# A change to a kernel

A Trainium2 kernel in raw Bass. Each change is traced through the code before it is run; then its result is given, and at the end why.

## The inputs

From the reference program:

~~~python
kernel_name = 'mk_flamingo_gated_d4_seqx_r4_3864b2'
~~~

The reference program's inputs, by name, type and shape:

~~~text
x: float32 [8, 256, 512]
ctx_2048: float32 [8, 256, 512]
g_xattn: float32 [4]
g_ffn: float32 [4]
L0_xattn_w: float32 [512]
L0_xattn_u: float32 [512]
L0_ffn_w_gate_up: float32 [2816, 512]
L0_ffn_w_down: float32 [512, 1408]
L0_ffn_norm_weight: float32 [512]
L1_xattn_Wq: float32 [512, 512]
L1_xattn_Wg: float32 [512, 512]
L1_xattn_bg: float32 [512]
L1_xattn_Wkv: float32 [1024, 512]
L1_xattn_Wo: float32 [512, 512]
L1_ffn_ln_gamma: float32 [512]
L1_ffn_ln_beta: float32 [512]
L1_ffn_spline_bases: float32 [64, 8, 16]
L1_ffn_spline_slopes: float32 [64, 8, 16]
L1_ffn_output_scale: float32 [64]
L2_xattn_time_decay: float32 [512]
L2_xattn_time_first: float32 [512]
L2_ffn_router_w: float32 [8, 512]
L2_ffn_down_w: float32 [8, 16, 512]
L2_ffn_up_w: float32 [8, 512, 16]
L3_xattn_decay: float32 []
L3_xattn_W_in: float32 [512, 512]
L3_xattn_b_in: float32 [512]
L3_xattn_W_out: float32 [512, 512]
L3_xattn_b_out: float32 [512]
L3_xattn_gamma: float32 [512]
L3_xattn_beta: float32 [512]
L3_ffn_Wq: float32 [512, 512]
L3_ffn_keys: float32 [4, 128, 2, 64]
L3_ffn_e_down: float32 [4096, 512]
L3_ffn_e_up: float32 [4096, 512]
~~~

## The kernel

This version passes the check below. Parts that the changes do not touch are left out, as marked.

~~~python
from contextlib import ExitStack
import concourse.bass as bass
from concourse import mybir
ALU = mybir.AluOpType
ACT = mybir.ActivationFunctionType
F32 = mybir.dt.float32
BF16 = mybir.dt.bfloat16
F32R = mybir.dt.float32r
U32 = mybir.dt.uint32
AX = mybir.AxisListType
P = 128
B, T, D = 8, 256, 512
N = B * T
NT = N // P
DC = D // P
TB = T // P
# ... lines 17 to 32 left out
        self.sems, self.before = [], Phase.last
    def sb(self, name, shape, dt=F32):
        return self.ctx.enter_context(self.nc.sbuf_tensor(f"{self.name}_{name}", shape, dt))
# ... lines 36 to 98 left out
def wkv_phase(nc, R, A, name, gate, w_name, u_name, KV=None, rows_dram=None, raw=None, wu=None):
    ph = Phase(nc, name)
    first = KV is not None
    X, ident, tg, stats = R["X"], R["ident"], R["tg"], R["stats"]
    HD = 32
    SHIFT, CAP = 20.0, 62.0
    GT = NT // 4 if first else NT
    NG = NT // GT
    m, var, rstd, w1, w2, nm = (ph.sb(n, [P, NT]) for n in ("m", "var", "rstd", "w1", "w2", "nm"))
    root = w2 if first else ph.sb("root", [P, NT])
    w, u = wu or (ph.sb("w", [P, DC]), ph.sb("u", [P, DC]))
    a, eu, kb, lam, ntg = (ph.sb(n, [P, DC]) for n in ("a", "eu", "kb", "lam", "ntg"))
    V = [ph.sb(f"V{k}", [P, DC, T]) for k in range(3)]
# ... lines 112 to 118 stand in the diff
    wu_in, v_in = ph.sem("wu_in"), [ph.sem(f"v_in{k}") for k in range(3)]
    step, var_ready, lnv_ready, rooted, nm_ready = (ph.sem(n) for n in ("step", "var", "lnv", "rooted", "nm"))
    made, w_min, w_ready, u_ready, edge = (ph.sem(n) for n in ("made", "w_min", "w_ready", "u_ready", "edge"))
    xn_ready, turned, ek_ready, ev_ready, q_ready, p_ready = (ph.sem(n) for n in ("xn", "turned", "ek", "ev", "q", "p"))
    den_ready, s_ready, p0_ready, ln_ready, r_ready = (ph.sem(n) for n in ("den", "s", "p0", "ln", "r"))
    t_ready, m_ready, y_ready, yT_ready, x_ready = (ph.sem(n) for n in ("t", "mr", "y", "yT", "x"))
    own = not first
    if own:
        rowsum, part = ph.sb("rowsum", [P, NT]), ph.sb("part", [P, 1])
        dev = [ph.sb(f"dev{j}", [P, D], BF16) for j in range(TB)]
        part_made, mean_ready, dev_ready = ph.sem("part"), ph.sem("mean"), ph.sem("dev")
# ... lines 130 to 132 left out
    if first:
        g = ph.sb("g", [P, 8])
        W, LT, tio = ph.sb("W", [P, DC, 2 * D]), ph.sb("LT", [P, DC, T]), ph.sb("tio", [P, T])
        E = [ph.sb(f"E{h}", [P, DC, T]) for h in range(2)]
# ... lines 137 to 148 left out
        zeroed, gated, filled, kc_ready, kb_ready, E_ready, EV_ready = (
            ph.sem(n) for n in ("zeroed", "gated", "filled", "kc", "kb_c", "E", "EV"))
# ... lines 151 to 161 left out
    def _(sp):
        ctxT = A["ctxT"].rearrange("(c p) n -> p c n", p=P)
        def load_v(b):
            sp.dma_start(V[b % 3][:, :, :], ctxT[:, :, b * T:(b + 1) * T]).then_inc(v_in[b % 3], 16)
# ... lines 166 to 206 left out
        for b in range(3, B + 3):
# ... lines 208 to 214 left out
            sp.wait_ge(s_ready, b - 2)
# ... lines 216 to 225 left out
    def _(pe):
        ph.tidy(pe)
        def turn(b):
            pe.wait_ge(xn_ready, b + 1)
            if b >= KS:
                pe.wait_ge(kc_ready if first else ek_ready, b + 1 - KS)
            for c in range(DC):
                for j in range(TB):
                    last = pe.transpose(k_ps[b % KS][:, c, j * P:(j + 1) * P], xn[b % 2][:, j, c * P:(c + 1) * P], ident[:, :])
            last.then_inc(turned, 1)
        def turn_back(b):
            pe.wait_ge(y_ready, b + 1)
            for j in range(TB):
                if b and first:
                    pe.wait_ge(x_ready, TB * (b - 1) + j + 1)
# ... lines 241 to 246 left out
                last.then_inc(yT_ready, 1)
        def begin_x(b):
            for j in range(TB):
                if b:
                    pe.wait_ge(x_ready, TB * (b - 1) + j + 1)
                pe.matmul(y_ps[j][:, :, :].rearrange("p c n -> p (c n)"), lhsT=ident[:, :], rhs=X[:, TB * b + j, :],
                          start=True, stop=False)
        def project_k(b, j):
            if j == 0:
                pe.wait_ge(v_in[b % 3], 16 * (b // 3 + 1))
            if b:
                pe.wait_ge(sk_ready, 2 * (b - 1) + j + 1)
            for c in range(DC):
                last = pe.matmul(kp_ps[j][:, :], lhsT=V[b % 3][:, c, j * P:(j + 1) * P], rhs=W[:, c, 0:D],
                                 start=(c == 0), stop=(c == DC - 1))
            last.then_inc(kp_ready, 1)
        def project_v(b, j):
            if 2 * b + j:
                pe.wait_ge(sv_ready, 2 * b + j)
            for c in range(DC):
                last = pe.matmul(vp_ps[:, :], lhsT=V[b % 3][:, c, j * P:(j + 1) * P], rhs=W[:, c, D:2 * D],
# ... lines 268 to 333 left out
    def _(act):
        def roots(k):
            sl = slice(k * GT, (k + 1) * GT)
# ... lines 337 to 340 left out
        def normalise(b):
            if b % (GT // TB) == 0:
                act.wait_ge(nm_ready, b // (GT // TB) + 1)
            if b >= 2:
                act.wait_ge(turned, b - 1)
            for j in range(TB):
                t = TB * b + j
                last = act.activation(xn[b % 2][:, j, :], X[:, t, :], ACT.Identity, bias=nm[:, t:t + 1], scale=rstd[:, t:t + 1])
            last.then_inc(xn_ready, 1)
        def weigh(b):
            h = b % 2
            if b >= 2:
                act.wait_ge(q_ready, b - 1)
                act.wait_ge(ev_ready, b - 1)
                if not first:
                    act.wait_ge(den_ready, b - 1)
            if first:
                act.wait_ge(kb_ready, b + 1)
                act.activation(ek[h][:, :, :], ek[h][:, :, :], ACT.Exp, bias=kb[:, 0:1]).then_inc(ek_ready, 1)
                act.activation(E[h][:, :, :], E[h][:, :, :], ACT.Exp, bias=kb[:, 0:1]).then_inc(E_ready, 1)
            else:
                act.wait_ge(turned, b + 1)
                for c in range(DC):
                    last = act.activation(ek[h][:, c, :], k_ps[b % KS][:, c, :], ACT.Exp, bias=kb[:, c:c + 1])
                last.then_inc(ek_ready, 1)
        def first_column(b):
            act.wait_ge(v_in[b % 3], 16 * (b // 3 + 1))
            if b:
                act.wait_ge(s_ready, b)
# ... lines 370 to 379 stand in the diff
        def keep_x(b):
            for j in range(TB):
                t = TB * b + j
                act.wait_ge(yT_ready, t + 1)
                whole = y_ps[j][:, :, :].rearrange("p c n -> p (c n)")
                if b < B - 1:
                    act.activation(X[:, t, :], whole, ACT.Copy, accum_out=rowsum[:, t:t + 1]).then_inc(x_ready, 1)
                else:
                    act.activation(X[:, t, :], whole, ACT.Copy).then_inc(x_ready, 1)
        def deviate(b):
            act.wait_ge(mean_ready, b + 1)
            for j in range(TB):
                t = TB * b + j
                if b:
                    act.wait_ge(dev_ready, t + 1 - TB)
# ... lines 395 to 420 left out
        def keep(b, k):
            act.wait_ge(S_ready, 2 * b + k + 1)
            for n in range(P // HD):
                d = slice(n * HD, (n + 1) * HD)
# ... lines 425 to 496 left out
    def _(pool):
        if first:
            pool.memset(ident[:, :], 0.0).then_inc(zeroed, 1)
            pool.iota(tio[:, :], pattern=[[1, T]], base=0, channel_multiplier=0, allow_small_or_imprecise_dtypes=True).then_inc(edge, 1)
            pool.wait_ge(zeroed, 1)
            pool.affine_select(out=ident[:, :], in_=ident[:, :], compare_op=ALU.not_equal, fill=1.0, base=0,
                               pattern=[[-1, P]], channel_multiplier=1).then_inc(zeroed, 1)
            pool.memset(R["ones"][:, :], 1.0)
            pool.memset(R["magic"][:, 0:1], MAGIC)
            pool.memset(R["magic"][:, 1:2], -MAGIC)
# ... lines 507 to 520 stand in the diff
            sl = slice(k * GT, (k + 1) * GT)
            if first:
                dve.wait_ge(x_in[k], 16)
                for t in range(k * GT, (k + 1) * GT):
                    last = dve.bn_stats(stats[:, t, :], X[:, t, :])
                last.then_inc(step, 1)
                n += 1
                dve.wait_ge(step, n)
            n = row_chain(dve, stats[:, sl, :], m[:, sl], var[:, sl], w1[:, sl], w2[:, sl], step, n)
            dve.wait_ge(step, n)
            dve.sem_inc(var_ready, 1)
# ... lines 532 to 538 left out
            dve.scalar_tensor_tensor(nm[:, sl], m[:, sl], -1.0, rstd[:, sl], ALU.mult, ALU.mult).then_inc(nm_ready, 1)
            if own:
                dve.memset(stats[:, sl, 5:6], 0.0)
            return n + 3
        def make_keys(b):
            h = b % 2
            dve.wait_ge(turned, b + 1)
            dve.tensor_tensor(ek[h][:, :, :], k_ps[0][:, :, :], LT[:, :, :], ALU.add).then_inc(kc_ready, 1)
            dve.wait_ge(kc_ready, b + 1)
            if b >= 2:
                dve.wait_ge(s_ready, b - 1)
# ... lines 550 to 573 stand in the diff
            dve.wait_ge(ev_ready, b + 1)
            if b:
                dve.wait_ge(s_ready, b)
            for c in range(DC):
                last = dve.tensor_tensor_scan(p[:, c, 1:T], a[:, c:c + 1].to_broadcast([P, T - 1]), ev[:, c, 0:T - 1],
                                              0.0, ALU.mult, ALU.add)
# ... lines 580 to 596 stand in the diff
                dve.tensor_tensor(s[:, :, :], E[h][:, :, :], p[:, :, :], ALU.add).then_inc(s_ready, 1)
            else:
                for c in range(DC):
                    last = dve.scalar_tensor_tensor(s[:, c, :], ev[:, c, :], eu[:, c:c + 1], p[:, c, :], ALU.mult, ALU.add)
# ... lines 601 to 609 stand in the diff
            dve.wait_ge(m_ready, b + 1)
            dve.scalar_tensor_tensor(y[:, :, :], den[:, :, :], -2.0, y[:, :, :], ALU.add, ALU.mult).then_inc(y_ready, 1)
        def add_to_x(b):
            for j in range(TB):
                t = TB * b + j
                dve.wait_ge(yT_ready, t + 1)
                dve.scalar_tensor_tensor(X[:, t, :], y_ps[j][:, :, :].rearrange("p c n -> p (c n)"),
                                         ntg[:, 0:1], X[:, t, :], ALU.mult, ALU.add).then_inc(x_ready, 1)
            for j in range(TB):
                t = TB * b + j
                dve.wait_ge(x_ready, t + 1)
# ... lines 621 to 643 left out
            at += 2
            dve.wait_ge(step, at)
            make_keys(0)
        else:
            dve.tensor_scalar(kb[:, :], u[:, :], SHIFT + 19.0, 83.0, ALU.max, ALU.min).then_inc(made, 1)
            dve.wait_ge(made, 1)
            dve.tensor_scalar(kb[:, :], kb[:, :], -1.0, 19.0, ALU.mult, ALU.add).then_inc(u_ready, 1)
            dve.tensor_scalar(u[:, :], u[:, :], 83.0, None, ALU.min).then_inc(u_ready, 1)
            dve.tensor_scalar(turner[:, :], ident[:, :], tg[:, gate:gate + 1], -1.0, ALU.mult, ALU.mult).then_inc(turner_made, 1)
            at = row_group(0, 0)
# ... lines 654 to 660 stand in the diff
            dve.tensor_scalar(ntg[:, 0:1], tg[:, gate:gate + 1], -1.0, None, ALU.mult).then_inc(step, 1)
            at += 1
        for i in range(B):
            if first and 0 < i < B - 1:
                make_keys(i + 1)
            sums(i)
            if first:
                context(i, 0)
            ratio(i)
            if first and i:
                add_to_x(i - 1)
            if first:
# ... lines 673 to 680 stand in the diff
        else:
            for t in range(NT - TB, NT):
                dve.wait_ge(x_ready, t + 1)
                dve.bn_stats(stats[:, t, :], X[:, t, :])
    ph.end()
def ternary_phase(nc, R, A, wgu_q, holes, unit, wgu, wd, sums):
    ph = Phase(nc, "ternary")
    F = A["L0_ffn_w_downT"].shape[0]
    FC = F // P
    tot, scale = ph.sb("tot", [P, 2]), ph.sb("scale", [P, 2])
# ... lines 691 to 700 left out
    def _(pe):
        pe.matmul(s_ps[:, :], lhsT=R["ones"][:, :], rhs=sums[:, :], start=True, stop=True).then_inc(added, 1)
        ph.tidy(pe)
    @block.scalar
    def _(act):
# ... lines 706 to 708 left out
        for n, (w, q, _) in enumerate(parts[own:]):
# ... lines 710 to 712 left out
            elif n:
# ... lines 714 to 716 left out
    def _(dve):
# ... lines 718 to 738 left out
        for n in range(own):
# ... lines 740 to 744 left out
            elif n == 1:
# ... lines 746 to 748 left out
def bitnet_phase(nc, R, A, wgu_q, wd_q, unit, hq, Wh, Wl, Wr, bg, gate):
    ph = Phase(nc, "L0f")
    X, identb, tg, stats, magic = R["X"], R["identb"], R["tg"], R["stats"], R["magic"]
# ... lines 752 to 778 left out
    h_turned, hqT_ready, o_ready, x_ready, st_ready = (ph.pair_sem(n) for n in ("h_turned", "hqT", "o", "x", "st"))
# ... lines 780 to 799 left out
    def _(pe):
# ... lines 801 to 827 left out
        def down(n, h):
            pe.wait_ge(hqT_ready, n + 3)
            pe.wait_ge(x_ready, n + 2)
# ... lines 831 to 895 left out
    def _(pool):
# ... lines 897 to 906 left out
        def one(n, h):
            pool.wait_ge(hk_ready, n + 3)
            pool.wait_ge(h_turned, n + 1)
            pool.tensor_tensor(hq[h][:, :], hid[h][:, :], magic[:, 1:2].to_broadcast([P, F]), ALU.add).then_inc(hq_ready, 1)
# ... lines 911 to 923 left out
    def _(dve):
        count_from_two(dve, xn_ready, am_ready, ac_ready, as_ready, xm_ready, hid_ready, hm_ready, hc_ready, hr_ready, hs_ready, hk_ready, x_ready, st_ready)
# ... lines 926 to 1002 left out
        def out(n, h):
            dve.wait_ge(o_ready, n + 3)
            dve.wait_ge(hs_ready, n + 3)
            dve.scalar_tensor_tensor(X[:, n, :], o_ps[:, :], at(s, n, 7), X[:, n, :], ALU.mult, ALU.add).then_inc(x_ready, 1)
        def measure(n, h):
            dve.wait_ge(x_ready, n + 3)
# ... lines 1009 to 1038 left out
def linear_attention_phase(nc, R, A, KV, Wh, Wl, bg, gate, room):
    ph = Phase(nc, "L1x")
    X, ident, tg, stats = R["X"], R["ident"], R["tg"], R["stats"]
    EPS, HD = 1e-6, 32
    CH = 2 * T
# ... lines 1044 to 1057 left out
    g_ps, d_ps, n_ps = ph.ps("g_ps", [P, CH]), ph.ps("d_ps", [P, 2, T]), ph.ps("n_ps", [P, 2, T])
# ... lines 1059 to 1061 left out
    qp_ready, gp_ready, r_ready, e_ready, q_ready, eg_ready = (ph.sem(n) for n in ("qp", "gp", "r", "e", "q", "eg"))
    nd_ready, dn_ready, dp_ready, rd_ready, ag_ready = (ph.sem(n) for n in ("nd", "dn", "dp", "rd", "ag"))
    agh_ready, agl_ready, o_ready, x_ready = (ph.sem(n) for n in ("agh", "agl", "o", "x"))
    block = ph.start()
    def since(eng, sem, value):
        if value > 0:
            eng.wait_ge(sem, value)
    @block.gpsimd
    def _(pool):
# ... lines 1071 to 1073 left out
        for u in range(NU):
            since(pool, nd_ready, DC * (u - 1))
            for b in range(2):
                g = slice((2 * u + b) * DC, (2 * u + b + 1) * DC)
                for n in range(P // HD):
                    d = slice(n * HD, (n + 1) * HD)
                    pool.tensor_copy(kv[u % 2][d, b, :, 0, d], KV[d, g, 0:HD])
                    last = pool.tensor_copy(kv[u % 2][d, b, :, 1, d], KV[d, g, HD:HD + 1].to_broadcast([HD, DC, HD]))
            last.then_inc(kv_ready, 1)
    @block.tensor
    def _(pe):
# ... lines 1085 to 1098 left out
        def attend(s):
            u, o = s // DC, s % DC
            pe.wait_ge(q_ready, s + 1)
# ... lines 1102 to 1104 left out
            for a, out in ((1, d_ps), (0, n_ps)):
                for b in range(2):
                    last = pe.matmul(out[:, b, :], lhsT=kv[u % 2][:, b, o, a, :], rhs=q[s % 2][:, b * T:(b + 1) * T],
                                     start=True, stop=True)
            last.then_inc(nd_ready, 1)
        def put_out(k):
            u, j = k // UT, k % UT
            pe.wait_ge(agl_ready, DC * (u + 1))
            since(pe, x_ready, k - 1)
# ... lines 1114 to 1120 left out
        for s in range(NS):
            u, o = s // DC, s % DC
            pe.wait_ge(xl_ready, UT * (u + 1))
            since(pe, q_ready, s - 1)
# ... lines 1125 to 1135 left out
    def _(act):
# ... lines 1137 to 1141 left out
        def keys(s):
            act.wait_ge(qp_ready, s + 1)
            since(act, q_ready, s - 1)
            act.activation(e[s % 2][:, :], q_ps[s % 2][:, :], ACT.Relu, scale=-1.0).then_inc(r_ready, 1)
            act.wait_ge(r_ready, s + 1)
# ... lines 1147 to 1151 left out
        def sums(s):
            act.wait_ge(nd_ready, s + 1)
            since(act, ag_ready, s - 1)
            act.activation(dn[s % 2][:, :], d_ps[:, :, :].rearrange("p b t -> p (b t)"), ACT.Identity, bias=eps[:, 0:1]).then_inc(dn_ready, 1)
# ... lines 1156 to 1168 left out
        for s in range(NS):
# ... lines 1170 to 1176 left out
            sums(s)
        high_out(NS - 1)
    @block.vector
    def _(dve):
# ... lines 1181 to 1183 left out
        def low_x(k):
            u, j = k // UT, k % UT
            dve.wait_ge(xh_ready, k + 1)
            c = slice(j * P, (j + 1) * P)
            dve.tensor_tensor(xl[u % 2][:, :, c], t_ps[:, :, :], xh[u % 2][:, :, c].bitcast(F32), ALU.subtract).then_inc(xl_ready, 1)
        def queries(s):
            dve.wait_ge(e_ready, s + 1)
            since(dve, nd_ready, s - 1)
            dve.scalar_tensor_tensor(q[s % 2][:, :], q_ps[s % 2][:, :], 0.0, e[s % 2][:, :], ALU.max, ALU.add).then_inc(q_ready, 1)
# ... lines 1193 to 1207 left out
        def add_to_x(k):
            dve.wait_ge(o_ready, k + 1)
            dve.scalar_tensor_tensor(X[:, k, :], o_ps[k % 2][:, :], tg[:, gate:gate + 1], X[:, k, :], ALU.mult, ALU.add).then_inc(x_ready, 1)
        def measure(k):
            dve.wait_ge(x_ready, k + 1)
# ... lines 1213 to 1265 left out
def spline_phase(nc, R, A, gate, mean, tw, tu):
    ph = Phase(nc, "L1f")
    X, ident, ones, tg, stats = R["X"], R["ident"], R["ones"], R["tg"], R["stats"]
# ... lines 1269 to 1289 left out
    rowsum, dev = ph.sb("rowsum", [P, NT]), [ph.sb(f"dev{h}", [P, D], BF16) for h in range(2)]
    mean_ready, dev_ready = ph.sem("mean"), ph.sem("dev")
# ... lines 1292 to 1301 left out
        ph.sem(n) for n in ("nm", "own", "sigs", "xn", "x_turned", "sgT", "scored"))
# ... lines 1303 to 1307 left out
    put_ready, x_ready, st_ready = ph.sem("put"), ph.pair_sem("x"), ph.pair_sem("st")
    C, Wi, Wo = ph.sb("C", [P, NT, D]), ph.sb("Wi", [P, DC, D]), ph.sb("Wo", [P, DC, D])
    K, rr, rt, wc = ph.sb("K", [P, 2]), ph.sb("rr", [P, T]), ph.sb("rt", [P, T]), ph.sb("wc", [P, TB + 1])
# ... lines 1311 to 1315 left out
        ph.sem(n) for n in ("kept", "wsel", "summed", "copied", "turned", "turned_back", "mixed", "mixed_back", "proj"))
# ... lines 1317 to 1319 left out
    def _(sp):
# ... lines 1321 to 1325 left out
        sp.dma_start(TAB[:, SC:SC + 1], A["L1_ffn_output_scale"].unsqueeze(1)).then_inc(tab_in, 16)
# ... lines 1327 to 1418 left out
    def _(act):
# ... lines 1420 to 1459 left out
        for t in range(NT - 1):
            act.wait_ge(x_ready, t + 3)
            act.activation(stats[:, t, 1:5:3], rowsum[:, t:t + 1].to_broadcast([P, 2]), ACT.Copy, scale=1.0 / D).then_inc(mean_ready, 1)
            act.wait_ge(mean_ready, t + 1)
# ... lines 1464 to 1471 left out
    def _(dve):
        count_from_two(dve, x_ready, st_ready)
# ... lines 1474 to 1500 left out
        dve.tensor_tensor(sigs[:, :, :], own[:, :, :], ss[:, 0, :].unsqueeze(2).to_broadcast([P, DC, NTL]), ALU.mult).then_inc(sigs_ready, 1)
# ... lines 1502 to 1505 left out
        for k in range(2):
            s = slice(k * H, (k + 1) * H)
            dve.wait_ge(scored, 2 * (k + 1))
            link(dve.tensor_reduce(CS[:, s, :], ts_ps[k][:, :, :].rearrange("p t (c a) -> p (t c) a", a=SL), AX.X, ALU.add))
            link(dve.scalar_tensor_tensor(CS[:, s, :], CS[:, s, :], 8.0, cio[:, :].unsqueeze(1).to_broadcast([P, H, NCL]), ALU.mult, ALU.add))
            link(dve.scalar_tensor_tensor(TS[:, s, :], ts_ps[k][:, :, :], 8.0,
                                          tio[:, :, :].rearrange("p a b -> p (a b)").unsqueeze(1).to_broadcast([P, H, NTL]), ALU.mult, ALU.add))
            link(dve.scalar_tensor_tensor(TS[:, s, :].rearrange("p t (c a) -> p (t c) a", a=SL),
                                          CS[:, s, :].rearrange("p t c -> p (t c)").unsqueeze(2).to_broadcast([P, H * NCL, SL]), 256.0,
                                          TS[:, s, :].rearrange("p t (c a) -> p (t c) a", a=SL), ALU.mult, ALU.add))
            link(dve.tensor_reduce(KM[:, s], TS[:, s, :], AX.X, ALU.max))
            dve.tensor_tensor(OH[:, s, :], TS[:, s, :], KM[:, s].unsqueeze(2).to_broadcast([P, H, NTL]), ALU.is_equal).then_inc(oh_made, 1)
            dve.wait_ge(oh_made, k + 1)
            for c in range(k * H // 4, (k + 1) * H // 4):
                ts = slice(4 * c, 4 * c + 4)
                if c > 1:
                    dve.wait_ge(xs_ready, c - 1)
                dve.tensor_tensor(four[c % 2].rearrange("p (t b a) -> p t a b", t=4, b=SL), XN[:, ts, :].rearrange("p t (a b) -> p t a b", b=SL),
                                  OH[:, ts, :].unsqueeze(3).to_broadcast([P, 4, NTL, SL]), ALU.mult).then_inc(xm_made, 1)
                dve.wait_ge(xm_made, c + 1)
                dve.tensor_reduce(XS[:, ts, :], four[c % 2].rearrange("p (t b a) -> p t b a", t=4, b=SL), AX.X, ALU.add).then_inc(xs_ready, 1)
# ... lines 1527 to 1533 left out
        for k in range(2):
            link(dve.tensor_tensor(TS[:, :, :], W1[:, :, :], XM[:, k, :].unsqueeze(2).to_broadcast([P, NT, NTL]), ALU.min))
# ... lines 1536 to 1540 left out
        link(dve.tensor_copy(rt[:, :], ones[:, 0:1].to_broadcast([P, T])))
        link(dve.tensor_tensor_scan(rr[:, :], K[:, 1:2].to_broadcast([P, T]), rt[:, :], 0.0, ALU.mult, ALU.add))
        link(dve.tensor_reduce(wc[:, TB:TB + 1], rr[:, :], AX.X, ALU.add))
        link(dve.tensor_copy(rt[:, :], rr[:, ::-1]))
        for j in range(TB):
            link(dve.tensor_tensor(rr[:, 0:P], rt[:, j * P:(j + 1) * P], ident[:, :], ALU.mult))
            link(dve.tensor_reduce(wc[:, j:j + 1], rr[:, 0:P], AX.X, ALU.add))
        link(dve.tensor_scalar(wc[:, :], wc[:, :], 1.0 / T, None, ALU.mult))
        link(dve.memset(wsel[:, :, :], 0.0))
        dve.wait_ge(b_in, 16)
        link(dve.tensor_scalar(bi[:, :], bi[:, :], wc[:, TB:TB + 1], None, ALU.mult))
        for b in range(B):
            last = dve.tensor_copy(wsel[:, TB * b:TB * (b + 1), b], wc[:, 0:TB])
# ... lines 1554 to 1559 left out
        link(dve.tensor_tensor(U[:, :, :], XS[:, :, :], RNG[:, :, 1:2].to_broadcast([P, NT, SL]), ALU.add))
        link(dve.tensor_tensor(U[:, :, :], U[:, :, :], RG[:, :].unsqueeze(2).to_broadcast([P, NT, SL]), ALU.mult))
# ... lines 1562 to 1567 left out
        link(dve.tensor_tensor(KN[:, :, :], kio[:, :].unsqueeze(1).to_broadcast([P, NT * SL, GR]),
                               GI[:, :, :].rearrange("p t j -> p (t j)").unsqueeze(2).to_broadcast([P, NT * SL, GR]), ALU.is_equal))
# ... lines 1570 to 1576 left out
        link(dve.tensor_tensor(DL[:, :, :], DL[:, :, :], LUT[:, :, SC:SC + 1].to_broadcast([P, NT, SL]), ALU.mult))
# ... lines 1578 to 1581 left out
        for c in range(NT // 4):
            ts = slice(4 * c, 4 * c + 4)
            if c > 1:
                dve.wait_ge(x_ready, 4 * (c - 1) + 2)
            dve.tensor_tensor(four[c % 2].rearrange("p (t a b) -> p t a b", t=4, b=SL), OH[:, ts, :].unsqueeze(3).to_broadcast([P, 4, NTL, SL]),
                              DL[:, ts, :].unsqueeze(2).to_broadcast([P, 4, NTL, SL]), ALU.mult).then_inc(put_ready, 1)
            dve.wait_ge(put_ready, c + 1)
            for t in range(4 * c, 4 * c + 4):
                put = four[c % 2][:, t % 4 * D:(t % 4 + 1) * D]
                if t < NT - 1:
                    dve.scalar_tensor_tensor(X[:, t, :], X[:, t, :], 1.0, put, ALU.mult, ALU.add,
                                             accum_out=rowsum[:, t:t + 1]).then_inc(x_ready, 1)
                else:
                    dve.tensor_tensor(X[:, t, :], X[:, t, :], put, ALU.add).then_inc(x_ready, 1)
        dve.wait_ge(x_ready, NT + 2)
        dve.bn_stats(stats[:, NT - 1, :], X[:, NT - 1, :]).then_inc(st_ready, 1)
    ph.end()
def experts_phase(nc, R, A, gate, late_gate, mean, Wq, Kd, gamma, beta, pr, sel):
    ph = Phase(nc, "L2f")
    X, ident, tg, stats = R["X"], R["ident"], R["tg"], R["stats"]
    E, I = 8, 16
    EI = E * I
# ... lines 1604 to 1606 left out
    W, up = ph.sb("W", [P, DC, EI + E]), ph.sb("up", [P, D])
    H, LG = ph.sb("H", [P, NT, EI]), ph.sb("LG", [P, NT, E])
    MX, WT, FI, K1, MK, RM = ph.sb("MX", [P, NT]), ph.sb("WT", [P, NT, E]), ph.sb("FI", [P, E]), ph.sb("K1", [P, NT, E]), ph.sb("MK", [P, NT, E]), ph.sb("RM", [P, NT, E])
# ... lines 1610 to 1619 left out
    a_ready, a_turned, aT_ready, o_ready, x_ready, st_ready = (ph.pair_sem(n) for n in ("a", "a_turned", "aT", "o", "x", "st"))
    v_in, Kd_zero, route_in, sel_made = (ph.sem(n) for n in ("v_in", "Kd_zero", "route_in", "sel_made"))
    block = ph.start()
    @block.sync
    def _(sp):
        sp.dma_start(W[:, :, 0:EI], A["L2_ffn_downT"].rearrange("(c p) n -> p c n", p=P)).then_inc(w_in, 16)
        sp.dma_start(W[:, :, EI:EI + E], A["L2_ffn_routerT"].rearrange("(c p) n -> p c n", p=P)).then_inc(w_in, 16)
        sp.dma_start(up[:, :], A["L2_ffn_up"]).then_inc(w_in, 16)
        sp.dma_start(bo[:, :], A["L3_xattn_b_out"].partition_broadcast(B)).then_inc(v_in, 16)
        sp.dma_start(gamma[:, :], A["L3_xattn_gamma"].partition_broadcast(P)).then_inc(v_in, 16)
        sp.dma_start(beta[:, :], A["L3_xattn_beta"].partition_broadcast(P)).then_inc(v_in, 16)
# ... lines 1631 to 1637 left out
    def _(pool):
        pool.iota(FI[:, :], pattern=[[-1, E]], base=E, channel_multiplier=0, allow_small_or_imprecise_dtypes=True).then_inc(iota_made, 1)
# ... lines 1640 to 1646 left out
    def _(pe):
# ... lines 1648 to 1669 left out
        def up_again(i):
            for h in range(2):
                pe.wait_ge(aT_ready, here(i, h))
                pe.wait_ge(x_ready, before(i, h))
# ... lines 1674 to 1686 left out
    def _(act):
# ... lines 1688 to 1695 left out
        def keep_hidden(i, h):
            act.wait_ge(h_ready, here(i, h))
            act.activation(H[:, 2 * i + h, :], h_ps[h][:, 0:EI], ACT.Silu).then_inc(H_ready, 1)
            act.activation(LG[:, 2 * i + h, :], h_ps[h][:, EI:EI + E], ACT.Copy).then_inc(LG_ready, 1)
# ... lines 1700 to 1715 left out
    def _(dve):
# ... lines 1717 to 1729 left out
        dve.wait_ge(v_in, 48)
# ... lines 1731 to 1737 left out
        dve.tensor_tensor(LG[:, :, :], LG[:, :, :], MX[:, :].unsqueeze(2).to_broadcast([P, NT, E]), ALU.subtract).then_inc(ex_asked, 1)
# ... lines 1739 to 1765 left out
        def add_to_x(i):
            for h in range(2):
                t = 2 * i + h
                dve.wait_ge(o_ready, here(i, h))
                dve.scalar_tensor_tensor(X[:, t, :], o_ps[h][:, :], tg[:, gate:gate + 1], X[:, t, :], ALU.mult, ALU.add).then_inc(x_ready, 1)
            for h in range(2):
                t = 2 * i + h
                dve.wait_ge(x_ready, here(i, h))
# ... lines 1774 to 1780 left out
def decay_phase(nc, R, gamma, beta, pr, sel, Wq, Kd, queries, sims, row):
    ph = Phase(nc, "L3x")
    X, stats = R["X"], R["stats"]
    HT, EARLY, HD, AT = NT // 2, 4, 4, NT - 3
    ident = R["ident"]
    m, var, rstd, root, w1, w2, mid, nmid, sq, rowsum = (
        ph.sb(n, [P, NT]) for n in ("m", "var", "rstd", "root", "w1", "w2", "mid", "nmid", "sq", "rowsum"))
    eps, part = ph.sb("eps", [P, 1]), ph.sb("part", [P, 1])
# ... lines 1789 to 1796 left out
    step, asked, rooted, eps_made, spread, part_made = (ph.sem(n) for n in ("step", "asked", "rooted", "eps_made", "spread", "part"))
    hroot_ready, row_ready, xn_ready, turned, xT_ready, q_ready, qT_ready, s_ready, sims_ready = (
        ph.sem(n) for n in ("hroot", "row", "xn", "turned", "xT", "q", "qT", "s", "sims"))
    mid_ready, y_ready, sq_ready, root_ready, z_ready, xb_ready, x_ready, mean_ready, st_ready = (
        ph.sem(n) for n in ("mid", "y", "sq", "root", "z", "xb", "x", "mean", "st"))
    block = ph.start()
    @block.gpsimd
    def _(pool):
        pool.memset(eps[:, :], LN_EPS).then_inc(eps_made, 1)
        pool.memset(part[:, :], 1.0 / D).then_inc(part_made, 1)
        for t in range(NT):
            pool.wait_ge(y_ready, t + 1)
            pool.tensor_tensor(X[:, t, :], X[:, t, :], beta[:, :], ALU.add).then_inc(xb_ready, 1)
        pool.wait_ge(part_made, 1)
        for t in range(AT):
            pool.wait_ge(x_ready, t + 1)
            pool.tensor_tensor(stats[:, t, 1:5:3], rowsum[:, t:t + 1].to_broadcast([P, 2]), part[:, 0:1].to_broadcast([P, 2]),
                               ALU.mult).then_inc(mean_ready, 1)
    @block.tensor
    def _(pe):
# ... lines 1817 to 1819 left out
        pe.wait_ge(y_ready, NT)
# ... lines 1821 to 1825 left out
        for h in range(2):
# ... lines 1827 to 1832 left out
            last.then_inc(q_ready, 1)
        for h in range(2):
# ... lines 1835 to 1837 left out
            last.then_inc(s_ready, 1)
    @block.scalar
    def _(act):
# ... lines 1841 to 1843 left out
        for g in range(2):
            for t in range(HT * g, HT * (g + 1)):
                act.wait_ge(y_ready, t + 1)
# ... lines 1847 to 1852 left out
            ts = slice(HT * g, HT * (g + 1))
            act.wait_ge(sq_ready, HT * (g + 1))
            act.activation(root[:, ts], sq[:, ts], ACT.Sqrt, scale=1.0 / D, bias=eps[:, 0:1]).then_inc(root_ready, 1)
        def square_x(t):
            act.wait_ge(mean_ready, t + 1)
# ... lines 1858 to 1869 left out
        def copy_query(h):
            act.wait_ge(q_ready, h + 1)
# ... lines 1872 to 1888 left out
        act.wait_ge(s_ready, 1)
        act.activation(sims[:, 0, :, :], s_ps[0], ACT.Copy).then_inc(sims_ready, 1)
    @block.vector
    def _(dve):
# ... lines 1893 to 1900 left out
        def make_y(t):
            if t % TB == 0:
                dve.wait_ge(spread, t // TB + 1)
            dve.scalar_tensor_tensor(Y[:, t, :], X[:, t, :], rstd[:, t:t + 1], bank[:, t // TB, :], ALU.mult, ALU.add).then_inc(y_ready, 1)
        def scale_y(g, n):
            ts = slice(HT * g, HT * (g + 1))
            dve.wait_ge(sq_ready, HT * (g + 1))
            dve.tensor_scalar(var[:, ts], sq[:, ts], 1.0 / D, LN_EPS, ALU.mult, ALU.add).then_inc(step, 1)
            dve.wait_ge(root_ready, g + 1)
            dve.reciprocal(w2[:, ts], root[:, ts]).then_inc(step, 1)
            dve.wait_ge(step, n + 2)
            dve.tensor_tensor(w1[:, ts], w2[:, ts], w2[:, ts], ALU.mult).then_inc(step, 1)
            dve.wait_ge(step, n + 3)
            dve.tensor_tensor(w1[:, ts], w1[:, ts], var[:, ts], ALU.mult).then_inc(step, 1)
            dve.wait_ge(step, n + 4)
            dve.tensor_scalar(w1[:, ts], w1[:, ts], -0.5, 1.5, ALU.mult, ALU.add).then_inc(step, 1)
            dve.wait_ge(step, n + 5)
            dve.tensor_tensor(w2[:, ts], w2[:, ts], w1[:, ts], ALU.mult).then_inc(step, 1)
            dve.wait_ge(step, n + 6)
            return n + 6
        def add_to_x(i):
            for h in range(2):
                t = 2 * i + h
                if i:
                    dve.wait_ge(x_ready, t - 1)
                dve.scalar_tensor_tensor(z[h][:, :], Y[:, t, :], mid[:, t:t + 1], gamma[:, :], ALU.subtract, ALU.mult).then_inc(z_ready, 1)
            for h in range(2):
# ... lines 1928 to 1930 left out
                if t < AT:
                    dve.scalar_tensor_tensor(X[:, t, :], z[h][:, :], w2[:, t:t + 1], X[:, t, :], ALU.mult, ALU.add,
                                             accum_out=rowsum[:, t:t + 1]).then_inc(x_ready, 1)
                else:
                    dve.scalar_tensor_tensor(X[:, t, :], z[h][:, :], w2[:, t:t + 1], X[:, t, :], ALU.mult, ALU.add).then_inc(x_ready, 1)
# ... lines 1936 to 1966 left out
        dve.wait_ge(x_ready, NT)
        for t in range(AT, NT):
            dve.bn_stats(stats[:, t, :], X[:, t, :])
        dve.wait_ge(s_ready, 2)
        dve.tensor_copy(sims[:, 1, :, :], s_ps[1]).then_inc(sims_ready, 1)
    ph.end()
def route_phase(nc, R, A, name, xT_dram, first, second, idx, wts, stat, gate, Wq, Kd, xT, sims, row):
    ph = Phase(nc, name)
    X, ident, stats = R["X"], R["ident"], R["stats"]
    NP = NT // 2
    HD, NK, KB = 4, 128, 8
# ... lines 1978 to 1989 left out
    sums, pk = two("sums", [P, HD, KB, KB]), two("pk", [P, HD, KB], U32)
    I, FW, PK = ph.sb("I", [P, 2, 2, S]), ph.sb("FW", [P, NT, S]), ph.sb("PK", [P, NT, S])
# ... lines 1992 to 2001 left out
    xn_ready, turned, xT_ready, q_ready, qT_ready, s_ready, sims_ready = (ph.pair_sem(n) for n in ("xn", "turned", "xT", "q", "qT", "s", "sims"))
    best_ready, at_ready, sums_ready, fin_ready, pk_ready, kept = (ph.pair_sem(n) for n in ("best", "at", "sums", "fin", "pk", "kept"))
# ... lines 2004 to 2012 left out
    def _(pool):
# ... lines 2014 to 2018 left out
        with pool.Fori(0, NP) as i:
            pool.wait_ge(kept, both(i))
            for k in range(3):
                pool.tensor_tensor(rank[:, 0, :, :], rank[:, 0 if k else 1, :, :],
                                   near[:, k:k + 1].unsqueeze(2).to_broadcast([P, 2, S]), ALU.add).then_inc(found, 1)
# ... lines 2024 to 2032 left out
    def _(pe):
        for s in (turned, q_ready, s_ready):
            pe.sem_inc(s, 4)
        def pair(i, *regroup):
# ... lines 2037 to 2042 left out
            for h in range(2):
# ... lines 2044 to 2051 left out
                last.then_inc(q_ready, 1)
            for h in range(2):
# ... lines 2054 to 2057 left out
                last.then_inc(s_ready, 1)
# ... lines 2059 to 2064 left out
    def _(act):
# ... lines 2066 to 2073 left out
        def pair(i, more):
# ... lines 2075 to 2081 left out
            for h in range(2):
                act.wait_ge(q_ready, here(i, h))
                act.wait_ge(s_ready, before(i, h))
                act.activation(qT[h][:, :, :], q_ps[h][:, :, :], ACT.Copy).then_inc(qT_ready, 1)
            for h in range(2):
                act.wait_ge(s_ready, here(i, h))
# ... lines 2088 to 2103 left out
    def _(dve):
# ... lines 2105 to 2112 left out
        def mask(j):
            dve.tensor_tensor(M2[:, j, :, :], rank[:, j, :, :].rearrange("p t s -> p (t s)").unsqueeze(2).to_broadcast([P, 2 * S, KB]),
                              kio[:, j, :].unsqueeze(1).to_broadcast([P, 2 * S, KB]), ALU.is_equal).then_inc(masked, 1)
# ... lines 2116 to 2119 left out
        def choose(i, masks):
# ... lines 2121 to 2130 left out
            for h in range(2):
                dve.wait_ge(best_ready, here(i, h))
                bh = best[h][:, :, :].rearrange("p (n two) k -> p n two k", two=2)
                dve.tensor_tensor(sums[h][:, :, :, :], bh[:, :, 0, :].unsqueeze(3).to_broadcast([P, HD, KB, KB]),
                                  bh[:, :, 1, :].unsqueeze(2).to_broadcast([P, HD, KB, KB]), ALU.add).then_inc(sums_ready, 1)
# ... lines 2136 to 2185 left out
def retrieve_phase(nc, R, A, name, xT_dram, rows_dram, first, second, idx, wts, stat, gate, out):
    ph = Phase(nc, name)
# ... lines 2188 to 2230 left out
    summed, y_ready, stored, out_last = ph.sem("summed"), ph.sem("y"), ph.sem("stored"), ph.sem("out_last")
# ... lines 2232 to 2240 left out
    def _(sp):
# ... lines 2242 to 2256 left out
        for a in range(begun[-1], TG):
            sp.wait_ge(y_ready, a + 1)
# ... lines 2259 to 2261 left out
    def _(pool):
# ... lines 2263 to 2274 left out
        for q in range(NQ):
            for k in range(NP):
# ... lines 2277 to 2279 left out
                if k == 2 and q:
                    pool.wait_ge(y_ready, begun[q])
# ... lines 2282 to 2293 left out
    def _(pe):
# ... lines 2295 to 2304 left out
        def begin(q):
            if q:
                pe.wait_ge(y_ready, begun[q])
# ... lines 2308 to 2318 left out
        def add_up(n, h, q, closing=False):
            pe.wait_ge(eul_ready, n + 3)
            pe.wait_ge(atl_ready, n + 3)
            for a in range(tiles[q]):
                for w, x in ((ath, euh), (ath, eul), (atl, euh)):
                    last = pe.matmul(o_ps[a][:, :], lhsT=w[h][:, a * P:(a + 1) * P], rhs=x[h][:, :], start=False, stop=False)
                if closing:
                    pe.matmul(o_ps[a][:, :], lhsT=zero[:, :], rhs=zero[:, 0:1].to_broadcast([P, D]), start=False, stop=True).then_inc(summed, 1)
# ... lines 2327 to 2441 left out
    def _(dve):
# ... lines 2443 to 2533 left out
        for q in range(NQ):
# ... lines 2535 to 2537 left out
            for a in range(tiles[q]):
                dve.wait_ge(summed, begun[q] + a + 1)
                dve.scalar_tensor_tensor(X[:, begun[q] + a, :], o_ps[a][:, :], tg[:, gate:gate + 1], X[:, begun[q] + a, :],
                                         ALU.mult, ALU.add).then_inc(y_ready, 1)
    ph.end()
def build(nc, A, out):
    with ExitStack() as ctx:
        def sb(name, shape, dt=F32):
            return ctx.enter_context(nc.sbuf_tensor(name, shape, dt))
# ... lines 2547 to 2550 left out
        xT = nc.dram_tensor("xT", (3, P, DC, D), F32, kind="Internal").ap()
        with nc.sbuf_tensor("X", [P, NT, D], F32) as X:
            R["X"] = X
            with nc.sbuf_tensor("KV", [P, B * DC, 33], F32) as KV, nc.sbuf_tensor("wgu", [P, DC, 2 * F], F32) as wgu, \
                    nc.sbuf_tensor("sums", [P, 35], F32) as sums, nc.sbuf_tensor("unit", [P, 3], F32) as unit:
# ... lines 2556 to 2558 left out
                with nc.sbuf_tensor("wd", [P, F // P, D], F32) as wd:
                    wkv_phase(nc, R, A, "L0x", 0, "L0_xattn_w", "L0_xattn_u", KV, raw=(wgu, wd, sums))
                    ternary_phase(nc, R, A, wgu_q, holes, unit, wgu, wd, sums)
                with nc.sbuf_tensor("Wh", [P, 3 * DC, D], F32R) as Wh, nc.sbuf_tensor("Wl", [P, 3 * DC, D], F32R) as Wl, \
                        nc.sbuf_tensor("bg", [P, DC], F32) as bg:
                    with nc.sbuf_tensor("Wr", [P, 3 * DC, D], F32) as Wr:
# ... lines 2565 to 2567 left out
            mean, first, second = (late.enter_context(nc.sbuf_tensor(n, s, d)) for n, s, d in (
# ... lines 2569 to 2571 left out
            with nc.sbuf_tensor("tw", [P, DC], F32) as tw, nc.sbuf_tensor("tu", [P, DC], F32) as tu:
                spline_phase(nc, R, A, 5, mean, tw, tu)
                wkv_phase(nc, R, A, "L2x", 2, "L2_xattn_time_decay", "L2_xattn_time_first", rows_dram=rows, wu=(tw, tu))
            with nc.sbuf_tensor("Wq", [P, DC, D], F32) as Wq, nc.sbuf_tensor("Kd", [P, 4, 2 * P], F32) as Kd:
                with nc.sbuf_tensor("gamma", [P, D], F32) as gamma, nc.sbuf_tensor("beta", [P, D], F32) as beta, \
                        nc.sbuf_tensor("pr", [B, D], F32) as pr, nc.sbuf_tensor("sel", [B, B, P], F32) as sel:
                    experts_phase(nc, R, A, 6, 3, mean, Wq, Kd, gamma, beta, pr, sel)
                    with nc.sbuf_tensor("queries", [P, DC, N], F32) as queries, nc.sbuf_tensor("sims", [P, 2, 8, P], F32) as sims, \
                            nc.sbuf_tensor("row", [P, 3, NT], F32) as row:
# ... lines 2581 to 2625 left out
~~~

## The check

Each version is built for the chip and then run in the instruction-level simulator with its race detector on. The run must end, and the outputs must be finite and agree with the reference within bounds. A version can fail by a data race, a semaphore race, a deadlock, NaN or inf, wrong values, a read of memory that it has not written, or a refusal by the build. The simulator fills memory that was never written with NaN and refuses most reads of bytes that still belong to an earlier tile.

## Change 1, to the kernel above

~~~diff
--- before.py
+++ after.py
@@ -112,7 +112,7 @@
     xn = [ph.sb(f"xn{h}", [P, TB, D]) for h in range(2)]
     ek = [ph.sb(f"ek{h}", [P, DC, T]) for h in range(2)]
     ev, p, q, den, s, r = (ph.sb(n, [P, DC, T]) for n in ("ev", "p", "q", "den", "s", "r"))
-    y = r if first else ph.sb("y", [P, DC, T])
+    y = s if first else ph.sb("y", [P, DC, T])
     KS = 1 if first else 2
     k_ps = [ph.ps(f"k_ps{h}", [P, DC, T]) for h in range(KS)]
     y_ps = [ph.ps(f"y_ps{j}", [P, DC, P]) for j in range(TB)]
@@ -370,10 +370,9 @@
             act.activation(p[:, :, 0:1], V[b % 3][:, :, 0:1], ACT.Copy).then_inc(p0_ready, 1)
         def invert(b):
             act.wait_ge(den_ready, b + 1)
-            if b and first:
-                act.wait_ge(yT_ready, TB * b)
-            elif b:
+            if b:
                 act.wait_ge(m_ready, b)
+                act.wait_ge(t_ready, b)
             act.activation(r[:, :, :], den[:, :, :], ACT.Ln).then_inc(ln_ready, 1)
             act.wait_ge(ln_ready, b + 1)
             act.activation(r[:, :, :], r[:, :, :], ACT.Exp, scale=-1.0).then_inc(r_ready, 1)
@@ -507,14 +506,42 @@
             for h in range(2):
                 for j in range(2):
                     pool.memset(sv[h][j][:, :, :, HD:HD + 1], 1.0).then_inc(filled, 1)
+        def value(b):
+            pool.wait_ge(ek_ready, b + 1)
+            pool.wait_ge(v_in[b % 3], 16 * (b // 3 + 1))
+            if b:
+                pool.wait_ge(p_ready, b)
+                if not first:
+                    pool.wait_ge(s_ready, b)
+            pool.tensor_tensor(ev[:, :, :], ek[b % 2][:, :, :], V[b % 3][:, :, :], ALU.mult).then_inc(ev_ready, 1)
+        def own_value(b):
+            pool.wait_ge(den_ready, b + 1)
+            pool.wait_ge(E_ready, b + 1)
+            pool.tensor_tensor(E[b % 2][:, :, :], E[b % 2][:, :, :], V[b % 3][:, :, :], ALU.mult).then_inc(EV_ready, 1)
+        def correct(b):
+            pool.wait_ge(r_ready, b + 1)
+            pool.tensor_tensor(den[:, :, :], den[:, :, :], r[:, :, :], ALU.mult).then_inc(t_ready, 1)
+        def mean_rows(b):
+            pool.wait_ge(x_ready, TB * (b + 1))
+            ts = slice(TB * b, TB * (b + 1))
+            pool.tensor_tensor(stats[:, ts, 1:5:3], rowsum[:, ts].unsqueeze(2).to_broadcast([P, TB, 2]),
+                               part[:, 0:1].unsqueeze(2).to_broadcast([P, TB, 2]), ALU.mult).then_inc(mean_ready, 1)
         if own:
             pool.memset(part[:, :], 1.0 / D).then_inc(part_made, 1)
             pool.wait_ge(part_made, 1)
-            for b in range(B if first else B - 1):
-                pool.wait_ge(x_ready, TB * (b + 1))
-                ts = slice(TB * b, TB * (b + 1))
-                pool.tensor_tensor(stats[:, ts, 1:5:3], rowsum[:, ts].unsqueeze(2).to_broadcast([P, TB, 2]),
-                                   part[:, 0:1].unsqueeze(2).to_broadcast([P, TB, 2]), ALU.mult).then_inc(mean_ready, 1)
+        value(0)
+        for i in range(B):
+            if first:
+                own_value(i)
+                if i + 1 < B:
+                    value(i + 1)
+                correct(i)
+            else:
+                if i:
+                    mean_rows(i - 1)
+                correct(i)
+                if i + 1 < B:
+                    value(i + 1)
     @block.vector
     def _(dve):
         def row_group(k, n):
@@ -550,24 +577,21 @@
             for c in range(DC):
                 last = dve.tensor_scalar(E[h][:, c, :], ek[h][:, c, :], u[:, c:c + 1], CAP, ALU.add, ALU.min)
             last.then_inc(kb_ready, 1)
-        def value(b):
+        def sums(b):
             dve.wait_ge(ek_ready, b + 1)
-            dve.wait_ge(v_in[b % 3], 16 * (b // 3 + 1))
-            if b:
-                dve.wait_ge(s_ready, b)
-                dve.wait_ge(p_ready, b)
-            dve.tensor_tensor(ev[:, :, :], ek[b % 2][:, :, :], V[b % 3][:, :, :], ALU.mult).then_inc(ev_ready, 1)
-        def sums(b):
             if b:
                 dve.wait_ge(den_ready, b)
             for c in range(DC):
                 last = dve.tensor_tensor_scan(q[:, c, 1:T], a[:, c:c + 1].to_broadcast([P, T - 1]), ek[b % 2][:, c, 0:T - 1],
                                               0.0, ALU.mult, ALU.add)
             last.then_inc(q_ready, 1)
-            if not first:
-                dve.wait_ge(q_ready, b + 1)
-                if b:
-                    dve.wait_ge(y_ready, b)
+            dve.wait_ge(q_ready, b + 1)
+            if b:
+                dve.wait_ge(y_ready, b)
+            if first:
+                dve.wait_ge(E_ready, b + 1)
+                dve.tensor_tensor(den[:, :, :], E[b % 2][:, :, :], q[:, :, :], ALU.add).then_inc(den_ready, 1)
+            else:
                 for c in range(DC):
                     last = dve.scalar_tensor_tensor(den[:, c, :], ek[b % 2][:, c, :], eu[:, c:c + 1], q[:, c, :], ALU.mult, ALU.add)
                 last.then_inc(den_ready, 1)
@@ -580,17 +604,11 @@
             last.then_inc(p_ready, 1)
         def ratio(b):
             h = b % 2
-            if first:
-                dve.wait_ge(q_ready, b + 1)
-                if b:
-                    dve.wait_ge(y_ready, b)
-                dve.wait_ge(E_ready, b + 1)
-                dve.tensor_tensor(den[:, :, :], E[h][:, :, :], q[:, :, :], ALU.add).then_inc(den_ready, 1)
-                dve.wait_ge(den_ready, b + 1)
-                dve.tensor_tensor(E[h][:, :, :], E[h][:, :, :], V[b % 3][:, :, :], ALU.mult).then_inc(EV_ready, 1)
             dve.wait_ge(p_ready, b + 1)
             dve.wait_ge(p0_ready, b + 1)
-            if b:
+            if b and first:
+                dve.wait_ge(yT_ready, TB * b)
+            elif b:
                 dve.wait_ge(m_ready, b)
             if first:
                 dve.wait_ge(EV_ready, b + 1)
@@ -601,9 +619,8 @@
                 last.then_inc(s_ready, 1)
         def invert(b):
             dve.wait_ge(r_ready, b + 1)
-            dve.tensor_tensor(den[:, :, :], den[:, :, :], r[:, :, :], ALU.mult).then_inc(t_ready, 1)
             dve.wait_ge(s_ready, b + 1)
-            if b:
+            if b and not first:
                 dve.wait_ge(yT_ready, TB * b)
             dve.tensor_tensor(y[:, :, :], s[:, :, :], r[:, :, :], ALU.mult).then_inc(m_ready, 1)
             dve.wait_ge(t_ready, b + 1)
@@ -654,7 +671,6 @@
         if first:
             make_keys(1)
         dve.wait_ge(w_ready, 1 if first else 2)
-        value(0)
         if first:
             at = row_group(1, at)
             dve.wait_ge(gated, 1)
@@ -673,8 +689,6 @@
                 if 1 < i + 1 < NG:
                     at = row_group(i + 1, at)
                 context(i, 1)
-            if i + 1 < B:
-                value(i + 1)
             invert(i)
         if first:
             add_to_x(B - 1)
~~~

### Trace

1. Hunks in order.
- Hunk 1: in the first phase (L0x) `y` becomes an alias of `s` instead of `r`. L2x keeps its own `y`.
- Hunk 2: ScalarE `invert` waits `m_ready` and `t_ready` at b in both phases. The `yT_ready` wait goes.
- Hunk 3: GpSimd gets `value`, `own_value`, `correct` and `mean_rows`. Buffers: ev, ek, V, E, den, r, stats, rowsum, part. Semaphores: `ev_ready`, `EV_ready`, `t_ready`, `mean_ready`.
- Hunk 4: VectorE loses `value`; `sums` now makes den in L0x too.
- Hunk 5: `ratio` loses den and E*V; in L0x it waits `yT_ready, TB * b`.
- Hunk 6: `invert` on VectorE loses den*r and, in L0x, the `yT_ready` wait.
- Hunks 7 and 8: the calls `value(0)` and `value(i + 1)` go from VectorE.

2. Alias `y = s`, L0x. `ratio(0)` writes s = E + p (s_ready 1). `invert(0)` waits r_ready 1 and s_ready 1, then writes s = s*r elementwise in place at the same addresses (m_ready 1). It waits t_ready 1 and m_ready 1, then makes y = (den-2)*y (y_ready 1). `turn_back(0)` waits y_ready 1 and raises `yT_ready` to 2. Can `ratio(1)` overwrite s while TensorE reads it? It waits `yT_ready, TB * b` = 2, so both transposes are finished. At b=7 it waits 14, which is batches 0 to 6. The in-place product needs no yT wait, since s was renewed after that wait.

3. r in L0x. Its readers at b-1 are s*r on VectorE (m_ready b) and den*r on GpSimd (t_ready b). TensorE no longer reads r. `invert(b)` on ScalarE waits both before Ln overwrites r, and `ln_ready` separates Ln from Exp. At b=0 nothing is waited for and nothing is due. L2x has the same two readers and waits. The dropped yT wait belonged to the old alias.

4. den. VectorE writes it in `sums(b)` after `y_ready, b`, so the previous final read has completed. ScalarE Ln reads it after den_ready b+1. GpSimd `correct(b)` waits r_ready b+1, which follows Exp, which follows ln_ready: Ln has read den before the in-place write. VectorE reads den only after t_ready b+1. Could the new q to den read be stale on VectorE? `dve.wait_ge(q_ready, b + 1)` stands before it. The next q scan waits den_ready b.

5. E in L0x. `sums(b)` waits E_ready b+1 and reads E; `own_value(b)` waits den_ready b+1 and E_ready b+1, then multiplies in place; `ratio(b)` waits EV_ready b+1. `make_keys(b)` overwrites E only past s_ready b-1, so that `ratio(b-2)`, and with it the GpSimd write, is complete. The moved E*V also reads V, with no v_in wait of its own: `value(b)`, earlier on GpSimd, waited `16 * (b // 3 + 1)`, which covers it.

6. ek, now read by GpSimd. `make_keys(2)` runs at i=1 and writes ek[0], with only `turned, 3` in front. Does VectorE know that `value(0)` has read ek[0]? The scan inside `sums(0)` waited ev_ready 1, earlier on the same queue. In general `make_keys(i+1)` follows `sums(i-1)`, which waited ev_ready i. `weigh` waits `q_ready, b - 1` and `ev_ready, b - 1` as well; in L2x it also waits den_ready at b-1.

7. ev. `value(b)` waits ek_ready b+1, v_in, and p_ready b for the scan's read. L0x skips s_ready: there s is formed from E and p, so the scan is the only printed reader. L2x's s reads ev and the wait `s_ready, b` stays. The scan waits ev_ready b+1.

8. V slots. `load_v(b)` is preceded by `s_ready, b - 2`. For b=3, s_ready 1 means `ratio(0)` is done, after p_ready 1 (hence ev_ready 1) and EV_ready 1. Both GpSimd reads of V[0] are over, and the next v_in increment is ordered behind GpSimd's wait for 16. In L2x p_ready carries the same order.

9. GpSimd legality. All operands are SBUF fp32 of matching shapes; no PSUM is touched. The Trainium skill's GPSIMD page warns that successive instructions do not synchronise its cores where one reads partitions that another core wrote. The new products stay on their own partitions, and their cross-instruction inputs come through semaphores of other engines.

10. Cycles, L0x. GpSimd order: value(0), own_value(0), value(1), correct(0), own_value(1), value(2), correct(1). `correct(0)` sits behind `value(1)`, which needs ek_ready 2. VectorE `invert(0)` needs t_ready 1. Does that add a dependence on `weigh(1)`? Removed VectorE code ran `value(i + 1)` before `invert(i)`, so the dependence existed. `weigh(1)` needs kb_ready 2 from the prologue. At i=3, `weigh(4)` needs kb_ready 5 from `make_keys(4)`, ahead of `sums(3)`. At i=7 no further value is called.

11. `ratio(i)` now waits for `turn_back(i-1)`. That needs y_ready i, from `invert(i-1)`, and x_ready through batch i-2, from `add_to_x(i-2)` in iteration i-1; both precede. `add_to_x(i-1)` directly after `ratio(i)` already demanded the same yT values, so the demand moves up by one function. A cycle would need TensorE to place `turn_back(i-1)` behind work fed by s_ready i+1, for instance through ScalarE `first_column(i+1)`. The TensorE and ScalarE main loops are left out, so their order is not settled here.

12. Cycles, L2x. GpSimd: value(0), correct(0), value(1), mean_rows(0), correct(1), value(2). `mean_rows(i-1)` needs `keep_x(i-1)` on ScalarE, fed by y_ready i. Must `weigh(i)` precede `keep_x(i-1)` there? The passing VectorE order forced it: y_ready i came from `invert(i-1)`, after `value(i)` and ek_ready i+1. So `value(i)` is not blocked by `keep_x(i-1)` or `deviate(i-1)`. `correct(i)` needs r_ready i+1 from `invert(i)`, which needs t_ready i, already given by `correct(i-1)`. Trouble needs `keep_x(i-1)` queued behind `invert(i+1)`; that order is not printed. `mean_rows` runs for 0 to 6, the old B-1 trips, matching `accum_out` under `b < B - 1`.

13. Semaphores. `ev_ready`, `EV_ready`, `t_ready` and `mean_ready` each have one printed incrementing engine, in loop order, once per batch. `den_ready` and `s_ready` stay on VectorE. Space: the alias change adds no tensor.

14. Weighing. Every moved access has a closing wait. The riskiest is the reuse of s as y in L0x, closed by `dve.wait_ge(yT_ready, TB * b)` in `ratio`. What remains is a possible hang from queue orders in left-out loops; the printed lines show no cycle. The forecast is that it passes.

Verdict before the run: it passes the check (chance of passing: 83 in 100).

### Result

The version passed the check. It also gave the right result on a Trainium2 chip.

## Why change 1 passed

A near version read memory that it had not written, or went out of bounds:

~~~text
RuntimeError: Attempt to read data for sbuf tensor L2x_ek0 (id: 191) accessed memory that's potentially conflicting with
  - L1f_XN (line 35, 
~~~

From that version to this one:

~~~diff
--- before.py
+++ after.py
@@ -579,4 +579,5 @@
             last.then_inc(kb_ready, 1)
         def sums(b):
+            dve.wait_ge(ek_ready, b + 1)
             if b:
                 dve.wait_ge(den_ready, b)
~~~

The easiest place to break was the first scan of `sums(b)`, which reads `ek[b % 2]` on VectorE. ScalarE's `weigh` finishes that buffer and increments `ek_ready`.

Before the change, `sums` had no `ek_ready` wait of its own. `value(0)` and later `value(i + 1)` ran earlier on the VectorE queue, and their `dve.wait_ge(ek_ready, b + 1)` covered the scan too. The change moves `value` to GpSimd, where its wait holds back GpSimd alone. The line `dve.wait_ge(ek_ready, b + 1)` at the head of `sums` restores the order. The later `ev_ready` and `E_ready` waits stand behind the scan and cannot serve it.

The near version differs by that line only. Its message names a read of `L2x_ek0` whose bytes conflict with `L1f_XN`, so the buffer had not yet been written under its new name. The reader is likely the scan of `sums(0)` in L2x, since the message names no instruction. L0x comes earlier in `build` and lacks the line in that version too; the message as shown reports nothing there.

The deciding rule is from the code, and the Trainium skill's overview supports it: engines run their own streams and synchronise only through semaphores. The chip run, given separately, was right.

The trace in hindsight. The forecast was right, by steps 2 to 8, which close the alias and the moved reads. The trace has a gap: step 6 asks whether `ek` is overwritten before GpSimd has read it, but no step asks what makes the first scan of `sums` wait for `weigh` once `value` has left VectorE. That wait, in the hunk step 1 sums up as "`sums` now makes den in L0x too", is the one the near version lacks. Steps 11 and 12 left the hang open because the TensorE and ScalarE main loops are not printed; the pass settles that for the simulated run, and the chip run completed as well.

To carry over. When a function moves to another engine, list each wait it made on the old queue and check which later reads there relied on it; here the q scan in `sums` needed its own `ek_ready` wait.
